# A change to a kernel

A Trainium2 kernel in raw Bass. Each change is traced through the code before it is run; then its result is given, and at the end why.

## The inputs

From the reference program:

~~~python
kernel_name = 'mk_adaln_ffn_d2_seqx_r4_87d449'
~~~

The reference program's inputs, by name, type and shape:

~~~text
x: float32 [64, 64, 1024]
cond_128: float32 [64, 128]
fside_S_0: float32 [64]
L0_cond_weight: float32 [64, 16, 9]
L0_cond_c_weight: float32 [64, 128]
L0_ffn_weight: float32 [1024, 1024]
L1_cond_W0: float32 [128, 128]
L1_cond_b0: float32 [128]
L1_cond_W1: float32 [128, 128]
L1_cond_b1: float32 [128]
L1_cond_W2: float32 [128, 8]
L1_cond_b2: float32 [8]
L1_cond_weight: float32 [8, 64, 64, 1]
L1_cond_bias_k: float32 [8, 64]
L1_ffn_W: float32 [1024, 1024]
L1_ffn_b: float32 [1024]
L1_ffn_A: float32 [1024, 32]
L1_ffn_Bmat: float32 [32, 1024]
L1_ffn_LiMEs: float32 [8, 32]
~~~

## The kernel

This version passes the check below. Parts that the changes do not touch are left out, as marked.

~~~python
from contextlib import ExitStack
import numpy as np
import concourse.bass as bass
from concourse import mybir
F32 = mybir.dt.float32
F16 = mybir.dt.float16
BF16 = mybir.dt.bfloat16
U32 = mybir.dt.uint32
I32 = mybir.dt.int32
ALU = mybir.AluOpType
ACT = mybir.ActivationFunctionType
AX = mybir.AxisListType
P = 128
B, CH, L = 64, 64, 1024
# ... lines 15 to 19 left out
NT = B // 2
NL = L // P
HALF = L // 2
NK, HID = 8, 128
R, E = 32, 8
ZR = R + E
# ... lines 26 to 28 left out
ZW = 64 + ZR
QMAX = 127.0
HALF_BIAS = 1536.0
MAGIC = 12582912.0 + 0x6600
# ... lines 33 to 37 left out
ORDER = tuple(range(KEPT, NT)) + tuple(range(KEPT))
NXB = 8
# ... lines 40 to 45 stand in the diff
BATCHES = ((0, 28), (28, 30), (30, NT))
PACK = {}
PACK_W = 0
for _name, _n in (("condT", B), ("w_ctx", GRP * P), ("fside", GRP), ("mw0", HID), ("mw1", HID), ("mw2", NK), ("mb01", 2), ("mb2", NK),
                  ("w8", NL * E), ("a", NL * R), ("limes", R), ("mixb", CH), ("limes4", 4 * R)):
    PACK[_name] = slice(PACK_W, PACK_W + _n)
    PACK_W += _n
PACK_1 = PACK["w8"].start
def program(nc, x, x_phases, conv_taps, pack, w_nat, w_rows, w_q, mix_w, w_b, b_ffn, out):
    ctx = ExitStack()
    with ctx:
        ctx.enter_context(nc.allow_non_contiguous_dma(reason="small weights"))
        def sb(name, shape, dt):
            return ctx.enter_context(nc.sbuf_tensor(name, shape, dt))
        sems = {}
        def sem(name):
            if name not in sems:
                sems[name] = ctx.enter_context(nc.semaphore(name))
            return sems[name]
        def wait(eng, name, val):
            if val > 0:
                eng.wait_ge(sem(name), val)
        ffn_wT = sb("ffn_wT", [P, 2, NL, L], F16)
        wq_nat = ffn_wT[:, :, :, :].rearrange("p a c l -> p (a c l)").bitcast(F32)
        ring = sb("ring", [P, RING, L], F32)
        ring_flat = ring[:, :, :].rearrange("p s l -> p (s l)")
        x2_sums = ring_flat.rearrange("p (s c t) -> p s c t", s=RING, c=NL)
        x2_cols = ring_flat.bitcast(F16).rearrange("p (s h c t) -> p s h c t", s=RING, h=2, c=NL)
        kw = [ring_flat[32 * g:32 * g + NK, 2 * L:3 * L] for g in range(4)]
# ... lines 75 to 84 stand in the diff
        split_flat = x_split[:, :, :, :].rearrange("p s a n -> p (s a n)").bitcast(F32)
        x_part = split_flat[:, 0:2 * L].rearrange("p (a n) -> p a n", a=2)
        yb = sb("yb", [P, 2, 8, MB], F32)
        yv = sb("yv", [P, 8, MB], F32)
        yq_both = sb("yq_both", [P, 2, L], BF16)
        yq = yv[:, :, :].bitcast(F16).rearrange("p s (m w) -> p s m w", w=2)[:, :, :, 0]
        yqT = yq_both[:, :, :].rearrange("p a (s m) -> p a s m", s=PH)
        f_all = sb("f_all", [P, 2 * L + 8], F16)
        f_both = f_all[:, 0:2 * L].rearrange("p (a l) -> p a l", a=2)
        f16 = f_both[:, 0, :]
        abs_junk = f_all[:, L:2 * L].bitcast(BF16)
        phase_junk = f_all[:, L:2 * L + 8].bitcast(BF16)
        x1 = sb("x1", [P, 2, L], F32)
# ... lines 98 to 103 left out
        ident = sb("ident", [P, P], F32)
# ... lines 105 to 110 left out
        pk = sb("pk", [P, PACK_W], F32)
# ... lines 112 to 126 left out
        attT = sb("attT", [4 * 32, B], F32)
# ... lines 128 to 131 left out
        wq_inv = sb("wq_inv", [P, NL], F32)
        z_w = sb("z_w", [P, NL, ZW], F16)
# ... lines 134 to 138 left out
        s_max = sb("s_max", [P, 9], F32)
        s_top = sb("s_top", [9, 1], F32)
        s_exp = sb("s_exp", [P, 7], F32)
        s_up = sb("s_up", [P, 7], F32)
# ... lines 143 to 185 left out
        ps = ctx.enter_context(nc.psum_tensor("ps", [P, 8 * 512], F32))
        def bank(n, k=1):
            return ps[:, n * 512:(n + k) * 512]
# ... lines 189 to 195 stand in the diff
        x1_dram = nc.dram_tensor("x1_scratch", [NT, P, L], F32, kind="Internal").ap()
        x2_dram = nc.dram_tensor("x2_scratch", [KEPT, P, L], F32, kind="Internal").ap()
        def acc_bank(t, h):
            if t == 0:
# ... lines 200 to 206 stand in the diff
            return bank(6 + h) if n % 2 == 0 else bank(h)
        def delta_bank(n, h):
            return bank(2 + 2 * (n % 2) + h)
        def pair_banks(j):
            return bank(6 + j % 2), bank(0), bank(7 - j % 2)
# ... lines 212 to 255 left out
        def _(sp):
            def load_wq(o):
                sp.dma_start(wq_nat[:, o * L:(o + 1) * L], w_q[o * P:(o + 1) * P, :]).then_inc(sem(f"wq_loaded{o}"), 16)
            def load_phases(t):
                if t < SPLIT:
                    wait(sp, "conv_ready", t - 2)
                elif SPLIT < t < SPLIT + 4:
                    wait(sp, "conv_ready", t - 3)
                elif t > SPLIT:
                    wait(sp, "xl_ready", splits(t - 3))
                sp.dma_start(phases(t), x_phases[t]).then_inc(sem(f"ph_loaded{ph_sem(t)}"), 16)
# ... lines 267 to 269 left out
            load_wq(0)
            sp.dma_start(pk[:, 0:PACK_1], pack[:, 0:PACK_1]).then_inc(sem("pack1_loaded"), 16)
            load_wq(1)
# ... lines 273 to 283 stand in the diff
            sp.dma_start(b_flat[:, :], w_b.rearrange("r (a l) -> (r a) l", a=4)).then_inc(sem("flat_loaded"), 16)
            sp.dma_start(kw_flat[:, :], mix_w.rearrange("k o i a -> (k o i a)").rearrange("(p n) -> p n", p=P)).then_inc(sem("flat_loaded"), 16)
# ... lines 286 to 311 stand in the diff
                wait(sp, "x1_ready", 2 * t + 2)
                sp.dma_start(x1_dram[t], x1[:, t % 2, :]).then_inc(sem(f"x1_saved{t % 2}"), 16)
# ... lines 314 to 323 left out
            def load_ws(k):
                if k == 0:
                    sp.wait_ge(sem("rank_hi_ready"), 6)
# ... lines 327 to 366 left out
            for c in range(1, NT + 3):
# ... lines 368 to 382 left out
                if c + 2 in split_steps:
                    load_w(NL + split_steps.index(c + 2))
                if c + 1 in sum_steps:
                    load_ws(sum_steps.index(c + 1))
# ... lines 387 to 392 left out
                if c == NT:
                    fetch_x1(0)
# ... lines 395 to 401 stand in the diff
                fetch_x1(n)
            load_t(3)
# ... lines 404 to 407 left out
            fetch_x2(8)
            fetch_x2(9)
# ... lines 410 to 416 stand in the diff
                if n + 2 < NT:
                    fetch_x2(n + 2)
                    fetch_x2(n + 3)
                fetch_x1(n)
                fetch_x1(n + 1)
        @block.tensor
# ... lines 423 to 440 stand in the diff
                    pe.wait_ge(sem("limesT_ready"), 1)
# ... lines 442 to 456 stand in the diff
                if t == SPLIT:
                    pe.wait_ge(sem("conv_h_ready"), 3)
# ... lines 459 to 462 left out
                def part(i, g, o, k, w, view, first=False, last=False):
                    a, n = parts[i]
                    return mm(ps_conv[o, g * 2 * MB:(g + 1) * 2 * MB], conv_h[k, n, g, w.start + o.start:w.start + o.stop], xp[k, a, g, :, view],
# ... lines 466 to 479 left out
            def conv(t):
                wait(pe, f"ph_loaded{t % 3}", 16 * (t // 3 + 1))
                wait(pe, "yb_ready", t)
                xp = x_ph[:, t % 3, :].rearrange("p (g b m) -> p g b m", g=GRP, b=2)
                lo, hi = slice(0, P // 2), slice(P // 2, P)
                here, there = slice(0, MB), slice(1, MW)
                def part(g, o, k, w, view, first=False, last=False):
                    return mm(ps_conv[o, g * 2 * MB:(g + 1) * 2 * MB], conv_w[k, g, w.start + o.start:w.start + o.stop], xp[k, g, :, view],
                              start=first, stop=last, skip_group_check=True)
                for g in range(GRP):
                    if g == 2 and t > 3:
                        wait(pe, "f_ready", 2 * t - 4)
                    part(g, lo, slice(0, P), slice(P, 2 * P), here, first=g % 2 == 0)
                    part(g, hi, slice(0, P), slice(0, P), there, first=g % 2 == 0)
                for g in range(2):
                    part(g, lo, hi, slice(0, P), there, last=g == 1)
                    part(g + 2, lo, lo, slice(0, P), there, last=g == 1)
                    part(g, hi, lo, slice(P, 2 * P), here, last=g == 1)
                    last = part(g + 2, hi, hi, slice(P, 2 * P), here, last=g == 1)
                last.then_inc(sem("conv_ready"), 1)
            def z_done(c):
                return max(2 * (c // 2) - 4, 0)
            def x_total(t):
                wait(pe, "xsum_ready", splits(t))
                wait(pe, "yinv_ready", t - LEAD)
                wait(pe, "x_scale_ready", 3 * splits(t - 1))
                top = x_sum[:, t:t + 1].bitcast(BF16)[:, 1:2]
                mm(ps_small[:, 140:141], ones_b[:, :], top, start=True, stop=True).then_inc(sem("x_total_psum"), 1)
            def batch_total(n):
                lo, hi = BATCHES[n]
                pe.wait_ge(sem("tile_sum_ready"), n + 1)
                wait(pe, "yinv_ready", hi)
                tops = t_sum[:, lo:hi].bitcast(BF16).rearrange("p (t w) -> p t w", w=2)[:, :, 1]
                mm(ps_small[:, 142:142 + hi - lo], ones_b[:, :], tops, start=True, stop=True).then_inc(sem("total_psum"), 1)
            def tokens_out(t):
                wait(pe, "yv_ready", t + 1)
                wait(pe, "yqT_ready", t)
                if t == 0:
                    pe.wait_ge(sem("agg_ready"), 4)
                for s in range(8):
                    o = 4 * (s % 2) + s // 2
                    last = tr(ps_trh[:, o * P:(o + 1) * P], yq[:, s, :], identh[:, :])
# ... lines 522 to 528 stand in the diff
                else:
                    pe.wait_ge(sem("lo_ready"), 2 * (t - KEPT))
                for k in range(NL):
# ... lines 532 to 538 stand in the diff
                if lo == 0:
                    wait(pe, "yqT_ready", t + 1)
                    wait(pe, "f_ready", 2 * t - 1 + h)
                    if t == 0:
                        pe.wait_ge(sem("wqT_ready"), 4 * h + 4)
                        pe.wait_ge(sem("wsc_ready"), h + 1)
                    elif h == 1:
                        wait(pe, "yb_ready", min(t + 3, NT))
                    if t >= NT - 2:
                        pe.wait_ge(sem("yb_ready"), NT)
                for p in range(lo, hi):
                    last = mm(acc_bank(t, h), yqT[:, t % 2, p, :], wqT[:, p, h * HALF:(h + 1) * HALF], start=p == 0, stop=p == PH - 1)
                if hi == PH:
                    last.then_inc(sem("acc_ready"), 1)
            def max_rows(t):
                wait(pe, "rowmax_ready", t + 1)
                wait(pe, "x_scale_ready", 3 * splits(min(t + LEAD, NT - 1)) - 2 if t >= 3 else 0)
                wait(pe, "bound_ready", len([hi for _, hi in BATCHES if hi <= t]))
                tr(ps_small[0:8, 0:P], rowmax[:, :], ident[:, :]).then_inc(sem("rowmaxT_ready"), 1)
            def max_back(t):
                wait(pe, "chanmax_ready", t + 1)
                tr(ps_small[:, 128:136], chanmax_rep[:, :, :].rearrange("p a c -> p (a c)"), ident[0:8, 0:8]).then_inc(sem("max_psum"), 1)
# ... lines 561 to 567 left out
            def rank_pair(t):
# ... lines 569 to 573 left out
                if t == 0:
                    pe.wait_ge(sem("z_col_ready"), 1)
                    pe.wait_ge(sem("rank_hi_ready"), 4)
# ... lines 577 to 621 left out
            def warm(n):
                for _ in range(n):
                    mm(bank(3)[:, 0:P], identb[:, :], identb[:, :], start=True, stop=True)
# ... lines 625 to 631 left out
            mm(bank(2)[:, 0:B], pk[:, PACK["mw0"]], pk[:, PACK["condT"]], start=True, stop=True).then_inc(sem("mlp_psum"), 1)
            warm(4)
            pe.wait_ge(sem("h_act"), 1)
            mm(bank(2)[:, 64:64 + B], pk[:, PACK["mw1"]], h0[:, :], start=True, stop=True).then_inc(sem("mlp_psum"), 1)
            warm(4)
            pe.wait_ge(sem("h_act"), 2)
            mm(bank(2)[0:B, 128:128 + NK], h1[:, :], pk[:, PACK["mw2"]], start=True, stop=True).then_inc(sem("mlp_psum"), 1)
            warm(8)
            pe.wait_ge(sem("conv_w_loaded"), 16)
            conv(0)
            wq_transposed(0)
# ... lines 643 to 679 stand in the diff
                while 2 * j + 2 <= z_done(c - 1) and len(logits_at[c]) < 2:
                    logits_at[c].append(j)
                    j += 1
            for c in range(3, NT):
                if c < SPLIT:
# ... lines 685 to 691 stand in the diff
                    mm(ps_small[:, 300:301], w_top[:, 0:1].to_broadcast([1, P]), ident[0:1, 0:1], start=True, stop=True).then_inc(sem("w_top_psum"), 1)
                if c > W_BOUND + 1:
                    wait(pe, "yinv_ready", c)
                    for j in logits_at[c]:
                        logits_out(j)
                int_product(c - 2, 0, 0, 4)
                if SPLIT <= c + LEAD < NT:
                    x_total(c + LEAD)
                for n in range(2):
                    if c == BATCHES[n][1]:
                        batch_total(n)
                int_product(c - 2, 0, 4, 8)
# ... lines 704 to 711 stand in the diff
                    z_bias_sums()
                if c == W_BOUND:
                    pe.wait_ge(sem("w_max_ready"), 1)
                    wait(pe, "yinv_ready", c + 1)
                    tr(ps_small[0:1, 160:288], w_max[:, :], ident[:, :]).then_inc(sem("w_top_psum"), 1)
# ... lines 717 to 720 left out
                if c == W_TURN:
                    pe.wait_ge(sem("w_sum_ready"), NL)
                    tr(rank_bank(0)[0:NL, 256:256 + P], w_sum[:, :], ident[:, :]).then_inc(sem("w_top_psum"), 1)
# ... lines 724 to 749 left out
            tr(ps_small[0:2, 0:P], gmx[:, 0:2], ident[:, :]).then_inc(sem("g_top_psum"), 1)
            dense(2, 0, 3, 6)
            pe.wait_ge(sem("gmax_ready"), 3)
            mm(ps_small[:, 128:130], g_top[:, 0:1].to_broadcast([2, P]), ident[0:2, 0:2], start=True, stop=True).then_inc(sem("g_top_psum"), 1)
# ... lines 754 to 841 left out
        def _(act):
            A = nc.scalar.activation
            def wq_out(o):
                act.wait_ge(sem("wqT_psum"), o + 1)
                A(wqT[:, :, o * P:(o + 1) * P], bank(6 + o % 2).bitcast(F16).rearrange("p (e c) -> p e c", e=PH),
                  ACT.Copy, bias=-HALF_BIAS).then_inc(sem("wqT_ready"), 1)
            def wsc_out(h):
# ... lines 849 to 857 stand in the diff
                A(abs_junk, x1[:, t % 2, :], ACT.Abs, accum_out=t_sum[:, t:t + 1]).then_inc(sem("x1sum_ready"), 1)
            def phase_sums(t):
# ... lines 860 to 863 left out
                A(phase_junk, phases(t), ACT.Abs, accum_out=x_sum[:, t:t + 1]).then_inc(sem("xsum_ready"), 1)
            def phase_high(t):
# ... lines 866 to 868 left out
                A(x_split[:, (t - SPLIT) % 2, 0, :], phases(t), ACT.Copy).then_inc(sem("xh_ready"), 1)
            def tokens_sb(t):
                wait(act, "yqT_psum", t + 1)
                wait(act, "acc_ready", 2 * (t - 1))
                A(yqT[:, t % 2, :, :].rearrange("m p (s c) -> m s p c", s=8),
                  ps_trh.rearrange("m (s p c) -> m s p c", s=8, p=PH), ACT.Copy, bias=-HALF_BIAS).then_inc(sem("yqT_ready"), 1)
            def high(t, h):
# ... lines 876 to 882 left out
                if t < KEPT:
                    A(x2_sums[:, t % RING, :, h * CH:(h + 1) * CH], bank(2 + h).rearrange("p (c t) -> p c t", c=NL),
                      ACT.Copy).then_inc(sem("hi_ready"), 1)
                    return
                A(x2_cols[:, t % RING, 0, :, h * CH:(h + 1) * CH], bank(2 + h).rearrange("p (c t) -> p c t", c=NL),
                  ACT.Copy, scale=t_up[:, t:t + 1]).then_inc(sem("hi_ready"), 1)
            def scale_rows(t):
                wait(act, "yinv_ready", t + 1)
                wait(act, "yqT_psum", t)
                for s in range(8):
                    last = A(yv[:, s, :], yb[:, t % 2, s, :], ACT.Copy, scale=yinv[:, s:s + 1], bias=MAGIC)
                last.then_inc(sem("yv_ready"), 1)
            def w_high(k):
                act.wait_ge(sem("w_scaled"), k + 1)
                A(ffn_wT[:, 0, k, :], wst[:, k % 2, :], ACT.Copy).then_inc(sem("w_hi_ready"), 1)
# ... lines 898 to 923 left out
            def x_high(j):
# ... lines 925 to 933 left out
                for i, lo in ((1, HALF), (0, 0)):
                    A(x_home(j, i)[:, 0, lo:L], x_tile(j, i)[:, lo:L], ACT.Copy).then_inc(sem("x_hi_ready"), 1)
            def s_high(j):
# ... lines 937 to 943 left out
                for i in (1, 0):
                    act.wait_ge(sem("s_sum_ready"), 4 * j + (2 if i else 4))
                    A(s_home(j, i)[:, :, 0, :], x_tile(j, i).rearrange("p (s n) -> p s n", s=2), ACT.Copy).then_inc(sem("s_hi_ready"), 1)
            def z_bias(k):
# ... lines 948 to 951 left out
                A(cols, cols, ACT.Copy, scale=z_col[64:ZW, :]).then_inc(sem("z_bias_ready"), 1)
            mb01 = pk[:, PACK["mb01"]]
            act.wait_ge(sem("mlp_psum"), 1)
            A(h0[:, :], bank(2)[:, 0:B], ACT.Gelu, bias=mb01[:, 0:1]).then_inc(sem("h_act"), 1)
            act.wait_ge(sem("mlp_psum"), 2)
            A(h1[:, :], bank(2)[:, 64:64 + B], ACT.Gelu, bias=mb01[:, 1:2]).then_inc(sem("h_act"), 1)
            act.wait_ge(sem("att_logits_ready"), 2)
            A(att_e[:, :], att[:, :], ACT.Exp, bias=att_s[:, 0:1]).then_inc(sem("att_exp_ready"), 1)
            act.wait_ge(sem("conv_w_loaded"), 16)
            act.wait_ge(sem("s_max_zeroed"), 1)
            A(abs_junk, conv_w[:, :, :].rearrange("p g n -> p (g n)"), ACT.Abs, accum_out=s_max[:, 6:7]).then_inc(sem("s_max_ready"), 1)
            wq_out(0)
            act.wait_ge(sem("mlp_psum"), 4)
# ... lines 965 to 1002 stand in the diff
                    row_sums(c - 3)
                if c in split_steps:
                    w_high(split_steps.index(c))
                if c in sum_steps:
# ... lines 1007 to 1015 stand in the diff
                    A(conv_h[:, 0, :, :], conv_w[:, :, :], ACT.Copy, scale=s_up[:, 6:7]).then_inc(sem("conv_h_ready"), 1)
                if c == 5:
                    act.wait_ge(sem("z_col_psum"), 1)
                    A(z_col[64:ZW, :], bank(7)[64:ZW, 0:1], ACT.Copy).then_inc(sem("z_col_ready"), 1)
# ... lines 1020 to 1023 left out
                if 9 <= c < 11:
                    n = 2 * (c - 9)
                    A(b_parts[n * R:(n + 1) * R, :], b_rank, ACT.Copy, scale=s_up[0:R, 3:4]).then_inc(sem("rank_hi_ready"), 1)
# ... lines 1027 to 1040 left out
            A(gate[:, 3], gate[:, 2], ACT.Exp).then_inc(sem("gate_exp_ready"), 1)
            act.wait_ge(sem("gate_in_ready"), 2)
            A(gate[:, 5], gate[:, 5], ACT.Exp, scale=-2.0).then_inc(sem("gate_exp_ready"), 1)
# ... lines 1044 to 1048 left out
            A(gateT, bank(2)[:, 0:P], ACT.Copy).then_inc(sem("gateT_ready"), 1)
            x_high(0)
            t_high(3)
            def z_high(i, k):
                act.wait_ge(sem("z_scaled"), i + 1)
                for n in range(2):
                    A(z_parts[n * R:(n + 1) * R, k * 1024:(k + 1) * 1024], zT[0:R, k * 1024:(k + 1) * 1024], ACT.Copy).then_inc(sem("z_high"), 1)
# ... lines 1056 to 1097 left out
        def _(pool):
            g = nc.gpsimd
            g.memset(ident[:, :], 0.0).then_inc(sem("ident_zero"), 1)
            g.memset(identb[:, :], 0.0).then_inc(sem("ident_zero"), 1)
            g.memset(identh[:, :], 0.0).then_inc(sem("ident_zero"), 1)
            pool.wait_ge(sem("ident_zero"), 3)
# ... lines 1104 to 1119 stand in the diff
                    wait(pool, f"x_loaded{t % 3}", 16 * (t // 3 + 1))
                    wait(pool, "mix_ready", 2 * t - 2)
# ... lines 1122 to 1124 left out
                g.tensor_tensor(x1[:, t % 2, s], x_in[:, t % 3, s], f16[:, s], ALU.add).then_inc(sem("x1_ready"), 1)
# ... lines 1126 to 1145 left out
            def x_low(j):
                for i, lo in ((1, HALF), (0, 0)):
                    pool.wait_ge(sem("x_hi_ready"), 2 * j + (1 if i else 2))
                    h = x_home(j, i)
                    g.tensor_tensor(h[:, 1, lo:L], x_tile(j, i)[:, lo:L], h[:, 0, lo:L], ALU.subtract).then_inc(sem("x_lo_ready"), 1)
# ... lines 1151 to 1194 left out
        def _(dve):
# ... lines 1196 to 1213 left out
                v.tensor_scalar(wq_scale[:, o:o + 1], wq_max[:, o:o + 1], 1.0 / QMAX, 1e-30, ALU.mult, ALU.max).then_inc(sem("wq_scaled"), 1)
            def wq_inverse(o):
                dve.wait_ge(sem("wq_scaled"), 2 * o + 1)
                v.reciprocal(wq_inv[:, o:o + 1], wq_scale[:, o:o + 1]).then_inc(sem("wq_scaled"), 1)
            def wq_round(o):
                dve.wait_ge(sem("wq_scaled"), 2 * o + 2)
                s = wq_nat[:, o * L:(o + 1) * L]
                v.tensor_scalar(s, s, wq_inv[:, o:o + 1], MAGIC, ALU.mult, ALU.add).then_inc(sem("wq_rounded"), 1)
# ... lines 1222 to 1226 left out
                dve.wait_ge(sem("mlp_psum"), 3)
# ... lines 1228 to 1243 left out
                    v.tensor_reduce(s_max[0:{2: E, 5: B}.get(n, P), n:n + 1], src, AX.X, ALU.max, apply_absolute_value=True).then_inc(sem("s_max_ready"), 1)
            def small_scales():
                dve.wait_ge(sem("s_top_psum"), 2)
                link(v.tensor_scalar(scal[:, 0:1], ps_small[:, 307:308], 1.0, None, ALU.mult))
                link(v.tensor_scalar(f_scal[:, 0:1], ps_small[:, 308:309], 1.01 * L * QMAX, None, ALU.mult))
                link(v.tensor_scalar(s_exp[:, :], ps_small[:, 300:307], 1e-20, None, ALU.max))
                link(v.tensor_scalar(s_exp[:, :].bitcast(U32), s_exp[:, :].bitcast(U32), EXPMASK, None, ALU.bitwise_and))
                v.tensor_scalar(s_up[:, :].bitcast(I32), s_exp[:, :].bitcast(I32), -1.0, float((254 + TOP) << 23), ALU.mult, ALU.add).then_inc(sem("s_scale_ready"), 1)
                v.tensor_scalar(s_down[:, :].bitcast(I32), s_exp[:, :].bitcast(I32), float(-(TOP << 23)), None, ALU.add).then_inc(sem("s_scale_ready"), 1)
                dve.wait_ge(sem("s_scale_ready"), 2)
            def rank_weights():
                dve.wait_ge(sem("rank_hi_ready"), 2)
                v.scalar_tensor_tensor(z_w[:, :, 64:64 + R], pk[:, PACK["a"]].rearrange("p (k r) -> p k r", k=NL), s_up[:, 1:2],
                                       z_w[:, :, 0:R], ALU.mult, ALU.subtract)
                v.scalar_tensor_tensor(z_w[:, :, 64 + R:64 + ZR], pk[:, PACK["w8"]].rearrange("p (k r) -> p k r", k=NL), s_up[:, 0:1],
                                       z_w[:, :, R:ZR], ALU.mult, ALU.subtract).then_inc(sem("z_w_ready"), 1)
            def delta_weights():
                dve.wait_ge(sem("rank_hi_ready"), 6)
                v.scalar_tensor_tensor(b_parts[R:2 * R, :], b_rank, s_up[0:R, 3:4], b_parts[0:R, :], ALU.mult, ALU.subtract).then_inc(sem("b_parts_ready"), 1)
                v.tensor_scalar(limes_n[:, :, :].rearrange("p i r -> p (i r)"), pk[:, PACK["limes4"]], s_up[:, 2:3], 2.0 ** -(TOP + 1), ALU.mult, ALU.mult).then_inc(sem("b_parts_ready"), 1)
            def conv_bias(t):
                wait(dve, "conv_ready", t + 1)
                wait(dve, "yv_ready", t - 1)
                wait(dve, "x_scale_ready", 3 * splits(t))
                sets = ps_conv.rearrange("p (s m) -> p s m", m=MB)
                bias = ybias[:, t, :, :].rearrange("p g b -> p (g b)").unsqueeze(2).to_broadcast([P, 8, MB])
                if t < SPLIT:
                    v.tensor_tensor(yb[:, t % 2, :, :], sets, bias, ALU.add).then_inc(sem("yb_ready"), 1)
                else:
                    v.scalar_tensor_tensor(yb[:, t % 2, :, :], sets, x_down[:, t:t + 1], bias, ALU.mult, ALU.add).then_inc(sem("yb_ready"), 1)
# ... lines 1274 to 1277 left out
            def row_max(t):
                wait(dve, "yb_ready", t + 1)
                wait(dve, "rowmaxT_ready", t)
                v.tensor_reduce(rowmax[:, :], yb[:, t % 2, :, :], AX.X, ALU.max, apply_absolute_value=True).then_inc(sem("rowmax_ready"), 1)
            def chan_max(t):
                wait(dve, "rowmaxT_ready", t + 1)
                wait(dve, "max_psum", t)
                link(v.tensor_reduce(chanmax[:, :], ps_small[0:8, 0:P].rearrange("p (a c) -> p c a", a=PH), AX.X, ALU.max))
                v.tensor_tensor(chanmax_rep[:, :, :], ps_small[0:8, 0:P].rearrange("p (a c) -> p a c", a=PH),
                                chanmax[:, :].unsqueeze(1).to_broadcast([8, PH, CG]), ALU.max).then_inc(sem("chanmax_ready"), 1)
            def scales(t):
                wait(dve, "max_psum", t + 1)
                v.tensor_scalar(yscale[:, :], ps_small[:, 128:136], 1.0 / QMAX, 1e-30, ALU.mult, ALU.max).then_inc(sem("scale_ready"), 1)
                v.tensor_tensor_reduce(tok_junk[:, :], ps_small[:, 128:136], (set_mask if t < SPLIT else set_mask_s)[:, :], scale=1.0 / QMAX, scalar=0.0,
                                       op0=ALU.mult, op1=ALU.add, accum_out=tok_scale[:, t:t + 1]).then_inc(sem("scale_ready"), 1)
                wait(dve, "scale_ready", 2 * t + 2)
                wait(dve, "yv_ready", t)
                v.reciprocal(yinv[:, :], yscale[:, :]).then_inc(sem("yinv_ready"), 1)
            def layer0(t, h):
                wait(dve, "acc_ready", 2 * t + h + 1)
                if t == 0:
                    dve.wait_ge(sem("wsc_ready"), h + 1)
                wait(dve, "scale_ready", 2 * t + 2)
                wait(dve, "x1_ready", 2 * t + h - 1)
                s = slice(h * HALF, (h + 1) * HALF)
                v.scalar_tensor_tensor(f16[:, s], acc_bank(t, h), tok_scale[:, t:t + 1], wsc_b[:, s], ALU.mult, ALU.mult).then_inc(sem("f_ready"), 1)
# ... lines 1304 to 1348 left out
            def rank_out(t):
# ... lines 1350 to 1356 left out
                for i in range(2):
# ... lines 1358 to 1364 left out
                    v.scalar_tensor_tensor(zT[0:ZR, cols], rank_bank(t)[0:ZR, i * P:(i + 1) * P], t_down[0:ZR, t + i:t + i + 1],
                                           z_lo[:, 0:P], ALU.mult, ALU.add).then_inc(sem("z_ready"), 1)
# ... lines 1367 to 1370 left out
            def pair_scales():
# ... lines 1372 to 1376 left out
                v.tensor_scalar(pair_inv[:, :].bitcast(I32), pair_down[:, :].bitcast(I32), -1.0, float(254 << 23), ALU.mult, ALU.add).then_inc(sem("pair_inv_ready"), 1)
# ... lines 1378 to 1383 left out
            def fold(n, h):
# ... lines 1385 to 1388 left out
                v.scalar_tensor_tensor(buf, dense_bank(n, h), unscale[:, t:t + 1], buf, ALU.mult, ALU.add).then_inc(sem("folded"), 1)
# ... lines 1390 to 1394 left out
            wq_round(0)
            wq_inverse(1)
            channel_bias()
            wq_round(1)
            attention_logits()
# ... lines 1400 to 1445 stand in the diff
                if c == W_TURN + 2:
                    row_ends_b()
                if c >= 6 and c % 2 == 0:
                    rank_out(c - 6)
                if SPLIT <= c + LEAD - 1 < NT:
                    scale_phases(c + LEAD - 1)
# ... lines 1452 to 1457 stand in the diff
                        dve.wait_ge(sem("total_psum"), n + 1)
                if SPLIT <= c + LEAD < NT:
# ... lines 1460 to 1463 left out
                if c == W_BOUND + 1:
                    dve.wait_ge(sem("w_top_psum"), 2)
                    link(v.tensor_scalar(w_exp[:, :], ps_small[:, 300:301], 1e-20, None, ALU.max))
                    link(v.tensor_scalar(w_exp[:, :].bitcast(U32), w_exp[:, :].bitcast(U32), EXPMASK, None, ALU.bitwise_and))
                    v.tensor_scalar(w_up[:, :].bitcast(I32), w_exp[:, :].bitcast(I32), -1.0, float((253 + TOP) << 23), ALU.mult, ALU.add).then_inc(sem("w_scale_ready"), 1)
                    v.tensor_scalar(w_down[:, :].bitcast(I32), w_exp[:, :].bitcast(I32), float(-((TOP - 1) << 23)), None, ALU.add).then_inc(sem("w_scale_ready"), 1)
# ... lines 1470 to 1489 left out
                if c == W_BOUND:
                    dve.wait_ge(sem("w_top_psum"), 1)
                    v.tensor_reduce(w_top[:, :], ps_small[0:1, 160:288], AX.X, ALU.max).then_inc(sem("w_max_ready"), 1)
                if c == W_BOUND - 1:
                    delta_weights()
                if c == W_BOUND - 1:
                    dve.wait_ge(sem("w_abs_ready"), NL)
                    v.tensor_reduce(w_max[:, :], w_part[:, :], AX.X, ALU.max).then_inc(sem("w_max_ready"), 1)
# ... lines 1498 to 1662 left out
def kernel(**inputs):
# ... lines 1664 to 1683 left out
    rows = dict(
# ... lines 1685 to 1690 left out
        w8=f["L1_ffn_W"][0:E].reshape(E, NL, P).transpose(2, 1, 0).reshape(P, NL * E),
# ... lines 1692 to 1708 left out
~~~

## The check

Each version is built for the chip and then run in the instruction-level simulator with its race detector on. The run must end, and the outputs must be finite and agree with the reference within bounds. A version can fail by a data race, a semaphore race, a deadlock, NaN or inf, wrong values, a read of memory that it has not written, or a refusal by the build. The simulator fills memory that was never written with NaN and refuses most reads of bytes that still belong to an earlier tile.

## Change 1, to the kernel above

~~~diff
--- before.py
+++ after.py
@@ -40,6 +40,7 @@
 PAIRS = KEPT // 2
 W_ABS, W_BOUND, W_SUMS, W_SPLIT, W_TURN = 3, 12, 13, 14, 27
 T_SCALE, T_SUMS = 29, 30
+POOL_ROUNDS, VECTOR_ROUNDS = (3, 4, 5), (0, 1, 2, 6, 7)
 LEAD = 3
 SPLIT = 3 + LEAD
 PHW = GRP * 2 * MW
@@ -75,10 +76,10 @@
         wqT = sb("wqT", [P, PH, L], BF16)
         wqT_flat = wqT[:, :, :].rearrange("p a l -> p (a l)").bitcast(F16)
         z_parts = wqT_flat[0:3 * R + 5, 0:NTOK]
-        mixT = sb("mixT", [P, NT, P], F32)
-        mix_flat = mixT[:, :, :].rearrange("p a t -> p (a t)").bitcast(F16)
+        mix_home = sb("mix_home", [P, 4 * L], F32)
+        mixT = mix_home[:, 0:NT * CH].rearrange("p (t o) -> p t o", t=NT)
+        mix_flat = mix_home[:, :].bitcast(F16)
         zT = sb("zT", [P, NTOK], F32)
-        agg = zT[:, 0:CH * 32].rearrange("b (i o) -> b i o", i=CH)
         x_in = sb("x_in", [P, 3, L], F32)
         x_ph = sb("x_ph", [P, 3, PHW], F32)
         x_split = sb("x_split", [P, 2, 2, PHW], F16)
@@ -189,7 +190,6 @@
         ps_conv, ps_mix, ps_tr, ps_small, ps_dense = bank(0, 2), bank(2, 2), bank(4), bank(5), bank(6, 2)
         ps_trh = ps_tr.bitcast(F16)
         ps_g = bank(2, 4)
-        agg_dram = nc.dram_tensor("agg_scratch", [2, B, CH, 32], F32, kind="Internal").ap()
         ends_dram = nc.dram_tensor("ends_scratch", [3, NT, P], F16, kind="Internal").ap()
         rows_dram = nc.dram_tensor("rows_scratch", [4, L], F16, kind="Internal").ap()
         aggb_dram = nc.dram_tensor("aggb_scratch", [B * CH], F32, kind="Internal").ap()
@@ -200,7 +200,7 @@
                 return bank(2 + h)
             return bank(6) if h == 0 and t < NT - 2 else bank(h)
         def agg_bank(g):
-            return bank((6, 7, 3, 4)[g])
+            return bank(3 + g % 2)
         def rank_bank(t):
             return bank(7) if t < NT - 4 else ps_tr
         def dense_bank(n, h):
@@ -273,11 +273,10 @@
             load_phases(0)
             sp.dma_start(conv_w[:, :, :], conv_taps).then_inc(sem("conv_w_loaded"), 16)
             load_wq(2)
+            load_wq(3)
             load_phases(1)
-            load_wq(3)
             for g in range(4):
-                sp.dma_start(kw[g].rearrange("k (h n) -> k h n", h=2),
-                             mix_w.rearrange("k (h g o) i a -> g k h (o i a)", h=2, g=4)[g]).then_inc(sem("kw_loaded"), 16)
+                sp.dma_start(kw[g], mix_w.rearrange("k (g o) i a -> g k (o i a)", g=4)[g]).then_inc(sem("kw_loaded"), 16)
             sp.dma_start(pk[:, PACK_1:PACK_W], pack[:, PACK_1:PACK_W]).then_inc(sem("pack2_loaded"), 16)
             load_wq(4)
             load_wq(5)
@@ -286,26 +285,17 @@
             sp.dma_start(bias_flat[:, :], b_ffn.rearrange("(p n) -> p n", n=NL)).then_inc(sem("flat_loaded"), 16)
             load_wq(6)
             load_wq(7)
+            load_phases(2)
             load_x(0)
-            load_phases(2)
             load_x(1)
             sp.dma_start(b_rank, w_b).then_inc(sem("b_loaded"), 16)
             load_phases(3)
             load_x(2)
             load_phases(SPLIT)
             sp.dma_start(bias_b[:, :], b_ffn[0:E].rearrange("(a l) -> a l", a=1).to_broadcast([P, E])).then_inc(sem("b_loaded"), 16)
-            sp.wait_ge(sem("agg_ready"), 4)
-            for h in range(2):
-                sp.dma_start(agg_dram[h], agg[h * B:(h + 1) * B]).then_inc(sem("scratch_saved"), 16)
-            sp.wait_ge(sem("scratch_saved"), 32)
-            sp.wait_ge(sem("zeros_ready"), 3)
-            for h in range(2):
-                for e in range(2):
-                    sp.dma_start(mixT[e * CH:(e + 1) * CH, :, e * CH + 32 * h:e * CH + 32 * h + 32],
-                                 agg_dram[h].rearrange("(t e) i o -> e i t o", e=2)[e]).then_inc(sem("mixT_loaded"), 16)
             sp.wait_ge(sem("agg_b_ready"), 1)
             sp.dma_start(aggb_dram.rearrange("(b o) -> b o", o=CH), agg_b[:, :]).then_inc(sem("scratch_saved"), 16)
-            sp.wait_ge(sem("scratch_saved"), 48)
+            sp.wait_ge(sem("scratch_saved"), 16)
             sp.dma_start(zT[64:ZW, :], aggb_dram.rearrange("(a n) -> a n", a=1).to_broadcast([ZR, NTOK])).then_inc(sem("agg_b_loaded"), 16)
             sp.dma_start(mixb_row[:, :], aggb_dram.rearrange("(t p) -> t p", p=P)).then_inc(sem("agg_b_loaded"), 16)
             def save_x1(t):
@@ -395,7 +385,7 @@
             sp.wait_ge(sem("row_parts_ready"), 4)
             sp.dma_start(rows_dram[0:2].rearrange("a (k n) -> k a n", n=P), w_ends[:, :, :]).then_inc(sem("scratch_saved"), 16)
             sp.dma_start(rows_dram[2:4].rearrange("a (p n) -> p a n", n=NL), b_ends[:, :, :]).then_inc(sem("scratch_saved"), 16)
-            sp.wait_ge(sem("scratch_saved"), 80)
+            sp.wait_ge(sem("scratch_saved"), 48)
             for row, i in ((0, 0), (1, 1), (2, 0), (3, 2), (4, 3)):
                 sp.dma_start(b_parts[3 * R + row:3 * R + row + 1, :], rows_dram[i:i + 1]).then_inc(sem("b_rows_loaded"), 16)
             for n in range(1, 6):
@@ -410,7 +400,7 @@
             sp.wait_ge(sem("row_ends_ready"), 3)
             for i in range(3):
                 sp.dma_start(ends_dram[i], row_ends[:, i, :]).then_inc(sem("scratch_saved"), 16)
-            sp.wait_ge(sem("scratch_saved"), 128)
+            sp.wait_ge(sem("scratch_saved"), 96)
             for row, i in ((0, 0), (1, 0), (2, 1), (3, 2), (4, 2)):
                 sp.dma_start(z_parts[3 * R + row:3 * R + row + 1, :], ends_dram[i:i + 1].rearrange("a t p -> a (t p)")).then_inc(sem("z_rows_loaded"), 16)
             for n in range(8, NT, 2):
@@ -423,18 +413,19 @@
         def _(pe):
             mm, tr = nc.tensor.matmul, nc.tensor.transpose
             def wq_transposed(o):
-                pe.wait_ge(sem("wq_rounded"), o + 1)
+                if o in POOL_ROUNDS:
+                    pe.wait_ge(sem("wq_rounded_pool"), POOL_ROUNDS.index(o) + 1)
+                else:
+                    pe.wait_ge(sem("wq_rounded"), VECTOR_ROUNDS.index(o) + 1)
                 if o == 0:
                     pe.wait_ge(sem("ident_ready"), 3)
                 wait(pe, "wqT_ready", o - 1)
-                if o == 3:
-                    pe.wait_ge(sem("agg_ready"), 2)
                 q = wq_nat[:, o * L:(o + 1) * L].bitcast(F16).rearrange("p (m e w) -> p e m w", e=PH, w=2)
                 for e in range(PH):
                     last = tr(bank(6 + o % 2).bitcast(F16)[:, e * P:(e + 1) * P], q[:, e, :, 0], identh[:, :])
                 last.then_inc(sem("wqT_psum"), 1)
             def wq_scales_out(h):
-                pe.wait_ge(sem("wq_rounded"), 4 * h + 4)
+                pe.wait_ge(sem("wq_scaled"), 8 * h + 8)
                 pe.wait_ge(sem("agg_ready"), 4)
                 if h == 0:
                     pe.wait_ge(sem("agg_b_ready"), 1)
@@ -442,15 +433,17 @@
                 for o in range(4 * h, 4 * h + 4):
                     last = mm(ps_mix[:, o * P:(o + 1) * P], wq_scale[:, o:o + 1].to_broadcast([P, P]), ident[:, :], start=True, stop=True)
                 last.then_inc(sem("wsc_psum"), 1)
-            def agg_weights():
-                pe.wait_ge(sem("attT_ready"), 1)
-                pe.wait_ge(sem("kw_loaded"), 64)
-                pe.wait_ge(sem("wqT_ready"), 3)
-                for h in range(2):
-                    for g in range(4):
-                        last = mm(agg_bank(g)[h * B:(h + 1) * B, :], attT[32 * g:32 * g + NK, :], kw[g][:, h * 512:(h + 1) * 512], start=True, stop=True)
-                        if h:
-                            last.then_inc(sem("agg_psum"), 1)
+            def agg_weights(j):
+                if j == 0:
+                    pe.wait_ge(sem("attT_ready"), 1)
+                    pe.wait_ge(sem("kw_loaded"), 64)
+                wait(pe, "agg_ready", 2 * j)
+                for o in range(16):
+                    for g in (2 * j, 2 * j + 1):
+                        for e in range(2):
+                            last = mm(agg_bank(g)[e * CH:(e + 1) * CH, o * NT:(o + 1) * NT], kw[g][:, o * CH:(o + 1) * CH],
+                                      attT[32 * g:32 * g + NK, :].rearrange("k (t e) -> k e t", e=2)[:, e, :], start=True, stop=True)
+                last.then_inc(sem("agg_psum"), 1)
             def split_conv(t):
                 wait(pe, "xl_ready", splits(t))
                 wait(pe, "yb_ready", t)
@@ -522,7 +515,7 @@
                 last.then_inc(sem("yqT_psum"), 1)
             def mix(t):
                 if t == 0:
-                    pe.wait_ge(sem("mixT_loaded"), 64)
+                    pe.wait_ge(sem("agg_ready"), 4)
                 wait(pe, "x1_ready", 2 * t + 2)
                 if t <= KEPT:
                     wait(pe, "hi_ready", 2 * t)
@@ -532,7 +525,7 @@
                     for j in range(2):
                         for e in range(2):
                             b, l = slice(e * CH, (e + 1) * CH), k * P + j * 64
-                            last = mm(bank(2 + e)[j * 64:(j + 1) * 64, k * CH:(k + 1) * CH], x1[b, t % 2, l:l + 64], mixT[b, t, b],
+                            last = mm(bank(2 + e)[j * 64:(j + 1) * 64, k * CH:(k + 1) * CH], x1[b, t % 2, l:l + 64], mixT[b, t, :],
                                       start=True, stop=True)
                 last.then_inc(sem("mix_ready"), 2)
             def int_product(t, h, lo=0, hi=PH):
@@ -643,37 +636,27 @@
             pe.wait_ge(sem("att_logits_ready"), 3)
             tr(bank(2)[:, 192:192 + B], att4[:, :, :].rearrange("b g k -> b (g k)"), ident[0:B, 0:B]).then_inc(sem("mlp_psum"), 1)
             wq_transposed(1)
-            warm(12)
+            wq_transposed(2)
+            agg_weights(0)
             max_rows(0)
-            wq_transposed(2)
             max_back(0)
             conv(1)
-            agg_weights()
+            wq_transposed(3)
+            wq_transposed(4)
+            agg_weights(1)
             pe.wait_ge(sem("pack2_loaded"), 16)
             mm(bank(2)[0:B, 256:256 + CH], attT[0:NK, :], pk[0:NK, PACK["mixb"]], start=True, stop=True).then_inc(sem("mlp_psum"), 1)
             tr(bank(2)[0:R, 384:384 + E], pk[0:E, PACK["limes"]], ident[0:E, 0:E]).then_inc(sem("mlp_psum"), 1)
+            conv(2)
             max_rows(1)
-            wq_transposed(3)
             tokens_out(0)
-            wq_transposed(4)
+            wq_scales_out(0)
+            wq_transposed(5)
             max_back(1)
-            wq_transposed(5)
-            wq_scales_out(0)
             int_product(0, 0)
             wq_transposed(6)
             wq_transposed(7)
             wq_scales_out(1)
-            pe.wait_ge(sem("s_max_ready"), 9)
-            pe.wait_ge(sem("yinv_ready"), 2)
-            tr(ps_small[0:9, 160:288], s_max[:, :], ident[:, :]).then_inc(sem("s_top_psum"), 1)
-            conv(2)
-            pe.wait_ge(sem("s_top_ready"), 1)
-            mm(ps_small[:, 300:309], s_top[:, 0:1].to_broadcast([9, P]), ident[0:9, 0:9], start=True, stop=True).then_inc(sem("s_top_psum"), 1)
-            int_product(0, 1)
-            tokens_out(1)
-            pe.wait_ge(sem("s_scale_ready"), 1)
-            max_rows(2)
-            max_back(2)
             logits_at = {c: [] for c in range(W_BOUND + 2, NT)}
             j = 0
             for c in logits_at:
@@ -685,7 +668,18 @@
                     conv(c)
                 else:
                     split_conv(c)
-                mix(c - 3)
+                if c == 3:
+                    max_rows(2)
+                    pe.wait_ge(sem("s_max_ready"), 9)
+                    pe.wait_ge(sem("yinv_ready"), 2)
+                    tr(ps_small[0:9, 160:288], s_max[:, :], ident[:, :]).then_inc(sem("s_top_psum"), 1)
+                    tokens_out(1)
+                    int_product(0, 1)
+                    max_back(2)
+                    pe.wait_ge(sem("s_top_ready"), 1)
+                    mm(ps_small[:, 300:309], s_top[:, 0:1].to_broadcast([9, P]), ident[0:9, 0:9], start=True, stop=True).then_inc(sem("s_top_psum"), 1)
+                else:
+                    mix(c - 3)
                 if c == W_BOUND + 1:
                     wait(pe, "yinv_ready", c)
                     pe.wait_ge(sem("w_max_ready"), 2)
@@ -704,8 +698,12 @@
                 int_product(c - 2, 1, 0, 3)
                 if c == W_BOUND + 1:
                     pe.wait_ge(sem("w_scale_ready"), 2)
+                if c == 3:
+                    pe.wait_ge(sem("s_scale_ready"), 1)
                 max_rows(c)
                 int_product(c - 2, 1, 3, 8)
+                if c == 3:
+                    mix(0)
                 tokens_out(c - 1)
                 max_back(c)
                 if c == 4:
@@ -849,9 +847,8 @@
                 act.wait_ge(sem("wsc_psum"), h + 1)
                 A(wsc_b[:, h * HALF:(h + 1) * HALF], bank(2 + h), ACT.Copy).then_inc(sem("wsc_ready"), 1)
             def agg_out(j):
-                act.wait_ge(sem("agg_psum"), j + 1)
-                A(agg[:, :, 8 * j:8 * j + 8].rearrange("b i o -> b o i"),
-                  agg_bank(j).rearrange("b (o i) -> b o i", o=8), ACT.Copy).then_inc(sem("agg_ready"), 1)
+                act.wait_ge(sem("agg_psum"), j // 2 + 1)
+                A(mixT[:, :, 16 * j:16 * j + 16], agg_bank(j).rearrange("p (o t) -> p t o", t=NT), ACT.Copy).then_inc(sem("agg_ready"), 1)
             def row_sums(t):
                 wait(act, "x1_ready", 2 * t + 2)
                 wait(act, "xsum_ready", splits(t + 3 + LEAD))
@@ -965,38 +962,37 @@
             A(attT[:, :], bank(2)[:, 192:192 + B], ACT.Copy).then_inc(sem("attT_ready"), 1)
             wq_out(1)
             wq_out(2)
-            scale_rows(0)
             agg_out(0)
             agg_out(1)
+            scale_rows(0)
+            wq_out(3)
             agg_out(2)
             agg_out(3)
-            act.wait_ge(sem("mlp_psum"), 5)
             act.wait_ge(sem("mlp_psum"), 6)
             A(agg_b[:, :], bank(2)[0:B, 256:256 + CH], ACT.Copy).then_inc(sem("agg_b_ready"), 1)
             act.wait_ge(sem("gate_w_ready"), 1)
             A(gate_w[0:R, E:2 * E], bank(2)[0:R, 384:384 + E], ACT.Copy).then_inc(sem("limesT_ready"), 1)
-            wq_out(3)
+            wq_out(4)
             tokens_sb(0)
-            wq_out(4)
+            wsc_out(0)
             wq_out(5)
-            wsc_out(0)
-            scale_rows(1)
             wq_out(6)
             wq_out(7)
             wsc_out(1)
+            scale_rows(1)
             tokens_sb(1)
-            scale_rows(2)
-            act.wait_ge(sem("s_scale_ready"), 2)
-            act.wait_ge(sem("zeros_ready"), 1)
             for c in range(3, NT):
                 if SPLIT <= c + LEAD < NT:
                     phase_sums(c + LEAD)
                 if SPLIT <= c + LEAD - 1 < NT:
                     phase_high(c + LEAD - 1)
+                scale_rows(c - 1)
                 if c == 3:
+                    act.wait_ge(sem("s_scale_ready"), 2)
                     A(x_more[:, 0, :], conv_w[:, :, :].rearrange("p g n -> p (g n)"), ACT.Copy, scale=s_up[:, 6:7]).then_inc(sem("conv_h_ready"), 1)
-                if c > 3:
-                    scale_rows(c - 1)
+                    act.wait_ge(sem("zeros_ready"), 1)
+                    A(z_w[:, :, 0:R], pk[:, PACK["a"]].rearrange("p (k r) -> p k r", k=NL), ACT.Copy, scale=s_up[:, 1:2]).then_inc(sem("rank_hi_ready"), 1)
+                    A(z_w[:, :, R:ZR], pk[:, PACK["w8"]].rearrange("p (k r) -> p k r", k=NL), ACT.Copy, scale=s_up[:, 0:1]).then_inc(sem("rank_hi_ready"), 1)
                 high(c - 3, 0)
                 high(c - 3, 1)
                 if c - 3 < SPLIT:
@@ -1007,9 +1003,6 @@
                     w_sums(sum_steps.index(c))
                 if 0 <= c - T_SCALE < 2:
                     t_scale(0, (c - T_SCALE,))
-                if c == 3:
-                    A(z_w[:, :, 0:R], pk[:, PACK["a"]].rearrange("p (k r) -> p k r", k=NL), ACT.Copy, scale=s_up[:, 1:2]).then_inc(sem("rank_hi_ready"), 1)
-                    A(z_w[:, :, R:ZR], pk[:, PACK["w8"]].rearrange("p (k r) -> p k r", k=NL), ACT.Copy, scale=s_up[:, 0:1]).then_inc(sem("rank_hi_ready"), 1)
                 if c == 4:
                     A(z_f[:, :, 0:R], pk[:, PACK["a"]].rearrange("p (k r) -> p k r", k=NL), ACT.Copy, scale=s_up[:, 1:2]).then_inc(sem("rank_hi_ready"), 1)
                     A(z_f[:, :, R:ZR], pk[:, PACK["w8"]].rearrange("p (k r) -> p k r", k=NL), ACT.Copy, scale=s_up[:, 0:1]).then_inc(sem("rank_hi_ready"), 1)
@@ -1104,16 +1097,15 @@
             for m in (ident, identb, identh):
                 g.affine_select(out=m[:, :], in_=m[:, :], compare_op=ALU.not_equal, fill=1.0, base=0,
                                 pattern=[[-1, P]], channel_multiplier=1).then_inc(sem("ident_ready"), 1)
-            def mixT_zero(e):
-                g.memset(mixT[e * CH:(e + 1) * CH, :, (1 - e) * CH:(2 - e) * CH], 0.0).then_inc(sem("zeros_ready"), 1)
             g.memset(ones16[:, :], 1.0)
             g.memset(ones_b[:, :], 1.0)
             g.memset(z_w[:, :, :], 0.0).then_inc(sem("zeros_ready"), 1)
-            pool.wait_ge(sem("zeros_ready"), 1)
-            mixT_zero(1)
-            pool.wait_ge(sem("zeros_ready"), 2)
-            mixT_zero(0)
-            pool.wait_ge(sem("zeros_ready"), 3)
+            def wq_round(o):
+                pool.wait_ge(sem("wq_scaled"), 2 * o + 2)
+                s = wq_nat[:, o * L:(o + 1) * L]
+                g.tensor_scalar(s, s, wq_inv[:, o:o + 1], MAGIC, ALU.mult, ALU.add).then_inc(sem("wq_rounded_pool"), 1)
+            for o in POOL_ROUNDS:
+                wq_round(o)
             def add_layer0(t, h):
                 wait(pool, "f_ready", 2 * t + h + 1)
                 if h == 0:
@@ -1400,46 +1392,40 @@
             attention()
             wq_maxima(2)
             wq_scales(2)
-            conv_bias(0)
             wq_inverse(2)
-            row_max(0)
             wq_round(2)
-            chan_max(0)
             wq_maxima(3)
             wq_scales(3)
-            scales(0)
             wq_inverse(3)
-            wq_round(3)
+            conv_bias(0)
+            row_max(0)
             wq_maxima(4)
             wq_scales(4)
-            conv_bias(1)
+            chan_max(0)
             wq_inverse(4)
-            row_max(1)
-            wq_round(4)
             wq_maxima(5)
             wq_scales(5)
-            chan_max(1)
+            scales(0)
             wq_inverse(5)
-            wq_round(5)
-            scales(1)
             wq_maxima(6)
             wq_scales(6)
+            conv_bias(1)
             wq_inverse(6)
+            row_max(1)
             wq_round(6)
             wq_maxima(7)
             wq_scales(7)
             wq_inverse(7)
+            wq_round(7)
+            conv_bias(2)
+            chan_max(1)
+            row_max(2)
+            scales(1)
+            layer0(0, 0)
             small_maxima()
-            wq_round(7)
-            layer0(0, 0)
+            chan_max(2)
             dve.wait_ge(sem("s_top_psum"), 1)
             v.tensor_reduce(s_top[:, :], ps_small[0:9, 160:288], AX.X, ALU.max).then_inc(sem("s_top_ready"), 1)
-            conv_bias(2)
-            small_scales()
-            row_max(2)
-            layer0(0, 1)
-            chan_max(2)
-            scales(2)
             for c in range(3, NT):
                 if c == W_TURN + 1:
                     dve.wait_ge(sem("w_top_psum"), 3)
@@ -1452,6 +1438,10 @@
                 if c in split_steps:
                     scale_w(split_steps.index(c))
                 conv_bias(c)
+                if c == 3:
+                    scales(2)
+                    layer0(0, 1)
+                    small_scales()
                 row_max(c)
                 for n in range(2):
                     if c == BATCHES[n][1]:
~~~

### Trace

1. The diff, in order.
- Constants: `POOL_ROUNDS` (3,4,5), `VECTOR_ROUNDS` (0,1,2,6,7).
- `mixT` becomes 64 columns per tile inside `mix_home`. `agg` (an alias of zT) and `agg_dram` go.
- `agg_bank` becomes bank 3 or 4.
- SP: wq(3) before phases(1), new `kw` layout, phases(2) before x(0), scratch round trip and `mixT_loaded` removed, `scratch_saved` thresholds lowered by 32.
- PE: `wq_transposed`, `wq_scales_out`, `agg_weights(j)`, `mix`, prologue order. The s_max transposition, `max_rows(2)`, `max_back(2)` and the s_top product move into c == 3.
- ACT: `agg_out`, prologue order, rank weights earlier.
- Pool: mixT zeroing gone, three wq rounds added.
- DVE: prologue reordered. `scales(2)`, `layer0(0, 1)` and `small_scales()` move after `conv_bias(3)`.

2. Sizes. `mix_home` is 4*1024 fp32 = 16 KiB. The old mixT was 32*128 fp32, the same 16 KiB. mixT now uses 2048 columns, and `mix_flat` spans the same bytes as before. Space is unchanged.

3. Mixing weights. Each `kw[g]` is 8 x 1024, with column o*64+i, o in 0..15. The product uses `kw[g][:, o*CH:(o+1)*CH]` (K=8, M=64) and attT columns 2t+e (N=32). Output goes to partitions e*64+i, column o*32+t, 16*32 = 512 columns, one bank. `agg_out` reads "p (o t) -> p t o" into `mixT[:, :, 16j:16j+16]`, so mixT[e*64+i, t, o] is right for image 2t+e. `mix` reads `mixT[b, t, :]`, which is 64 x 64, all written. Both operands start at partition 32g.

4. Do two row tiles meet in one bank? In j=0, g=0 writes bank 3 and g=1 writes bank 4. In j=1, g=2 and g=3 reuse them after `agg_ready` 2, when ACT has read both banks. No meeting. Later, `tokens_out(0)` (bank 4) and `wq_scales_out` (banks 2, 3) wait for `agg_ready` 4.

5. `scratch_saved`: 16 after agg_b, 48 after the row parts, 96 after three more. The waits 16, 48, 96 are full counts each time.

6. Rounding. The Pool waits `wq_scaled` 8, 10, 12 for o=3,4,5, each reached by the matching `wq_inverse`. PE waits `wq_rounded_pool` 1, 2, 3 and, for o=6,7, `wq_rounded` 4, 5. The operands are SBUF fp32, and the Pool touches no PSUM. `wq_scales_out` waits for 8 and 16 scale increments, covering o 0..3 and 4..7. ACT's `zeros_ready` 1 still comes from the z_w memset. Whether left-out lines use higher counts cannot be seen.

7. Is there a cycle in the prologue? DVE `scales(0)` needs `max_back(0)`, after `agg_weights(0)`, which needs `attT_ready`; ACT gives that before `wq_out(1)`. PE `wq_transposed(4)` needs `wqT_ready` 3 (`wq_out(2)`); `agg_weights(1)` needs `agg_out(1)`. `conv(2)` needs `yb_ready` 2, given before round 6. `scales(1)` needs `max_back(1)`, after `tokens_out(0)` (`yv_ready` 1), scales out, and `wq_transposed(5)` (`wqT_ready` 4). `layer0(0, 0)` needs `int_product(0, 0)`. All are reachable; `gate_w_ready` is incremented in unseen lines.

8. c == 3. `conv(3)` waits `yb_ready` 3, then PE runs `max_rows(2)` (`rowmax_ready` 3). DVE supplies both before `scales(1)`. PE then waits `s_max_ready` 9 and `yinv_ready` 2, and transposes into `ps_small[0:9, 160:288]`. The printed waits of this stretch are satisfiable.

9. Who else is in bank 5 then? `ps_small` is bank(5). `max_rows(2)` increments `rowmaxT_ready` to 3. DVE's `chan_max(2)` waits only for `rowmaxT_ready` 3 and `max_psum` 2, then reads `ps_small[0:8, 0:P]` twice. PE's next instruction writes partitions 0..8, columns 160..287, of the same bank and quadrant.

10. Does a wait separate them? `yinv_ready` 2 comes from `scales(1)`, and the small maxima also precede `chan_max(2)` on DVE. Both can be met while `chan_max(2)` has yet to run. `chan_max(2)` in turn does not wait for `s_top_psum`; that wait follows it. Neither is ordered against the other. Before the change the transposition stood ahead of `max_rows(2)`, so `yinv_ready` 2 meant the bank had no reader left. The Trainium skill's PSUM page states that a TensorE write and a VectorE read in one bank and quadrant collide even at disjoint columns.

11. Next sites. After `chan_max(2)`, DVE reads `ps_small[0:9, 160:288]` into s_top. PE's `max_back(2)` waits only `chanmax_ready` 3 and writes columns 128..135 of bank 5, so it can overlap this read. `s_top_ready` 1 comes before `scales(2)`, so the s_top product into columns 300..308 can overlap `scales(2)` reading 128..135, released by `max_psum` 3. `x_total(6)` waits `yinv_ready` 3 and writes column 140, while `small_scales` may read 300..308; `s_scale_ready` 1 is waited for only later, before `max_rows(3)`.

12. Do the surrounding waits show that such overlap is normally excluded? `max_rows` waits for `x_scale_ready` and `bound_ready`, and `x_total` for `yinv_ready`; these touch disjoint columns of bank 5, so they guard the bank. The new c == 3 block lacks equivalent guards.

13. `mix(0)` later in c == 3 writes banks 2, 3 after `x1_ready` 2, which follows both layer0 reads. `int_product(1, 1)` in bank 1 waits `yb_ready` 4. These close.

14. Weighing: layout, counts and visible waits hold. The unordered TensorE writes and VectorE reads of bank 5 are present at four places, the first being the s_max transposition against `chan_max(2)`. The forecast is a PSUM bank race there. The remaining doubt is whether the detector compares whole banks or only bytes.

Verdict before the run: it fails with a data race (chance of passing: 14 in 100).

### Result

The version failed with a data race.

~~~text
PsumBankConflict: PSUM bank conflict (core 0): PE WRITE(ps) and the earlier DVE READ(ps) both use PSUM bank 5, partitions 0-31, and nothing orders them: the earlier instruction is DVE instruction #56 and engine PE is only synchronized with DVE instructions through #54.
Prior Instruction I-8606 : DVE TENSOR_TENSOR_REDUCE out=[dt.float32@tok_junk_set:[[8, 128], [1, 8]], dt.float32@tok_scale_set+1:[[32, 128], [1, 1]]] in=[dt.float32@ps_set+2688:[[4096, 128], [1, 8]], dt.float32@set_mask_set:[[8, 128], [1, 8]], 0, 0.007874015748031496] isa_opcode=174 verify=True op_name=TENSOR_TENSOR_REDUCE rd1_en=True subdim=0 shape=CustomDveShape.TTSS imm2=0.0 row=1 perf_max=0 stateful=False 
Current Instruction I-954 :  PE Matmult wait:S[rowmax_ready]>=3 out=[dt.float32@ps_set+2560:[[4096, 8], [1, 128]]] in=[dt.float32@ident_set:[[128, 128], [1, 128]], dt.float32@rowmax_set:[[8, 128], [1, 8]]] start_tensor_calc=True stop_tensor_calc=True is_transpose=True tile_size=(128, 32) tile_position=(0, 0)  update:S[rowmaxT_ready]++1
~~~

## Trying a fix

PE's refused write is `max_rows(2)` (`rowmax_ready` 3) into `ps_small`, bank 5. The earlier DVE read, #56, is the `tok_scale` reduction of `scales(1)`. The changed DVE order puts `row_max(2)` ahead of `scales(1)`, so `rowmax_ready` 3 covers only #54. The change also put `max_rows(2)` before the `yinv_ready` 2 wait, which would cover #56. Steps 8 and 10 passed over this pair; it is earlier than the forecast one. The wait belongs before `max_rows(2)`. The four pairs of steps 10 and 11 have the same gap: the s_max transposition needs `chanmax_ready` 3, `max_back(2)` needs `s_top_ready` 1, the s_top product needs `yinv_ready` 3, and `x_total(6)` needs `s_scale_ready` 1. Each count follows the read concerned on DVE, so waits suffice and the new order stays.

~~~diff
--- before.py
+++ after.py
@@ -670,12 +670,14 @@
                     split_conv(c)
                 if c == 3:
+                    pe.wait_ge(sem("yinv_ready"), 2)
                     max_rows(2)
                     pe.wait_ge(sem("s_max_ready"), 9)
-                    pe.wait_ge(sem("yinv_ready"), 2)
+                    pe.wait_ge(sem("chanmax_ready"), 3)
                     tr(ps_small[0:9, 160:288], s_max[:, :], ident[:, :]).then_inc(sem("s_top_psum"), 1)
                     tokens_out(1)
                     int_product(0, 1)
+                    pe.wait_ge(sem("s_top_ready"), 1)
                     max_back(2)
-                    pe.wait_ge(sem("s_top_ready"), 1)
+                    pe.wait_ge(sem("yinv_ready"), 3)
                     mm(ps_small[:, 300:309], s_top[:, 0:1].to_broadcast([9, P]), ident[0:9, 0:9], start=True, stop=True).then_inc(sem("s_top_psum"), 1)
                 else:
@@ -690,4 +692,6 @@
                         logits_out(j)
                 int_product(c - 2, 0, 0, 4)
+                if c == 3:
+                    pe.wait_ge(sem("s_scale_ready"), 1)
                 if SPLIT <= c + LEAD < NT:
                     x_total(c + LEAD)
@@ -699,6 +703,4 @@
                 if c == W_BOUND + 1:
                     pe.wait_ge(sem("w_scale_ready"), 2)
-                if c == 3:
-                    pe.wait_ge(sem("s_scale_ready"), 1)
                 max_rows(c)
                 int_product(c - 2, 1, 3, 8)
~~~

Each bank 5 write in the block now follows the preceding DVE read. The new risk is a cycle, but none shows: `chan_max(2)` needs only `max_rows(2)`; `scales(2)` needs `conv(3)`, `max_back(2)` and `yv_ready` 2; `small_scales` needs the s_top product and `int_product(0, 1)`, all earlier on PE. No count or space changes. A second fault in left-out lines, such as a higher `zeros_ready` wait or buffer reuse under the new order, stays possible, so a pass is likely but not sure. Chance of passing: 70 in 100.

The patched version passed the check.

The run confirms that the patched order passes the detector and hangs nowhere; it was not run on a chip. The patch cures the fault. The four waits beyond `yinv_ready` 2 follow from the code, but no run tested them singly. The patch also holds back work outside bank 5: `tokens_out(1)` and `int_product(0, 1)` now stand behind the wait for `chan_max(2)`, and the two `int_product` pieces before `max_rows(3)` behind `s_scale_ready` 1. The try's "`chan_max(2)` needs only `max_rows(2)`" leaves out `max_psum` 2, which `max_back(1)` gives earlier on PE, so no cycle follows.

## Why change 1 failed

The rule, from the Trainium skill's PSUM page and the message alike, is that a PE write and a DVE read in one bank and 32-partition quadrant must be ordered, even at disjoint columns.

Before the change this pair was ordered more than once. PE waited for `yinv_ready` 2, `s_top_ready` 1 and `s_scale_ready` 1 before `max_rows(2)`, and `row_max(2)` stood after `scales(1)` on the DVE. The change put `max_rows(2)` ahead of those waits and `row_max(2)` ahead of `scales(1)`.

The fault matters on a chip: per the same page, overlapping accesses raise `PSUM_COLLISION` and reads can return wrong data. Whether the timings overlap on a chip was not tried.

The trace in hindsight. The kind of failure and bank 5 were right, but the reported pair was missed. Step 14 is false in "the first being the s_max transposition against `chan_max(2)`": the first is `max_rows(2)` against `scales(1)`. Its "four places" should be five. Step 8 had the deciding fact, that DVE supplies `rowmax_ready` 3 before `scales(1)`, yet tested it only for deadlock.

The four pairs of steps 10 and 11 hold from the code, though no run reported them; the patched version orders each with a wait. The result settles step 14's doubt: the detector compares bank and partitions, not bytes alone, since the two accesses share no column.

To carry over. When a prologue is reordered across PE and another engine that uses PSUM, list every PE write into a shared bank, beginning with the first moved one. Check that each read or write by the other engine in the same bank and 32-partition quadrant is ordered before or after it, other columns included.
